# A change to a kernel

A Trainium2 kernel in raw Bass. Each change is traced through the code before it is run; then its result is given, and at the end why.

## The inputs

The reference program's inputs, by name, type and shape:

~~~text
L0_attn_x: float32 [4, 1024, 128]
L0_attn_wq: float32 [128, 32]
L0_attn_bq: float32 [32]
L0_attn_wqc: float32 [32, 0]
L0_attn_bqc: float32 [0]
L0_attn_wqr: float32 [128, 128]
L0_attn_bqr: float32 [128]
L0_attn_wkv: float32 [128, 32]
L0_attn_bkv: float32 [32]
L0_attn_wkr: float32 [128, 128]
L0_attn_bkr: float32 [128]
L0_attn_wkc: float32 [32, 0]
L0_attn_bkc: float32 [0]
L0_attn_wv: float32 [32, 128]
L0_attn_bv: float32 [128]
L0_attn_wo: float32 [128, 128]
L0_attn_bo: float32 [128]
L0_ffn_ln_scale: float32 [128]
L0_ffn_ln_bias: float32 [128]
L0_ffn_gate_w: float32 [8, 128]
L0_ffn_Wg: float32 [8, 128, 256]
L0_ffn_Wu: float32 [8, 128, 256]
L0_ffn_Wd: float32 [8, 256, 128]
L0_ffn_sWg: float32 [128, 256]
L0_ffn_sWu: float32 [128, 256]
L0_ffn_sWd: float32 [256, 128]
~~~

## The kernel

This version passes the check below. Parts that the changes do not touch are left out, as marked.

~~~python
from contextlib import ExitStack
import numpy as np
import concourse.bass as bass
from concourse import mybir
F32 = mybir.dt.float32
F32R = mybir.dt.float32r
BF16 = mybir.dt.bfloat16
I32 = mybir.dt.int32
ALU = mybir.AluOpType
ACT = mybir.ActivationFunctionType
AX_X = mybir.AxisListType.X
P = 128
B, S, E = 4, 1024, 128
H, HD = 16, 8
DC = 32
NE, INTER = 8, 256
EPS = 1e-5
SCALE = HD ** -0.5
NEG = -3.0e38
CT = 512
NT = CT // P
CHUNKS = B * S // CT
PAIRS = CHUNKS // 2
GH = 4
NG = H // GH
G = B * NG
# ... lines 27 to 33 left out
TOKENS = B * S
PICKS = 2 * TOKENS
REGION = TOKENS + P
# ... lines 37 to 40 left out
COL_W, COL_ID = P, P + 1
PAIR_T = 2 * NT
T_RANK, T_BASE, T_EDGE, T_UPTO, T_TILE, T_DUMP = 0, 64, 128, 160, 224, 296
# ... lines 44 to 46 left out
def wait(eng, sem, value):
    if not isinstance(value, int) or value > 0:
        eng.wait_ge(sem, value)
# ... lines 50 to 92 left out
JOIN = 5
def wide_items(g):
# ... lines 95 to 97 left out
    nxt = [("max", 1, i) for i in range(0 if g == 0 else EARLY, NM)] if g + 1 < G else []
    neg = [("neg", 1, 0)] if g + 1 < G else []
    early = [("max", 2, i) for i in range(EARLY)] if g + 2 < G else []
# ... lines 101 to 105 left out
    slots, at = [[] for _ in range(GH * NS)], 0
    for i, item in enumerate(seq):
        at = max(at, i * (GH * NS - 1) // max(N_ITEMS, len(seq)))
        if item[0] == "out":
            at = max(at, GH * (LAG + 2 + (0 if item[2] else HALF0 - 1)))
        slots[at].append(item)
    return slots
N_ITEMS = NM + 1 + 2
FIRST_T = 40
# ... lines 115 to 122 stand in the diff
    return g // NG - 1
def side_items(g, slot):
    q = side_pair(g)
    places = {**SIDE, **LAST_SIDE} if q == PAIRS - 2 else SIDE
    return [(kind, q) for kind, at in places.items()
            if q >= 0 and at == (g % NG, slot) and (kind != "base" or q == 0) and (kind != "count" or q == PAIRS - 2)]
def units():
# ... lines 130 to 140 left out
def out_parts():
    first = UNITS.index(("tile", LEFT_P + 2, 0))
    plan = [[("sum", 0)], [("stats", 0)], [("shift", 0), ("sum", 1)], [("stats", 1)], [("shift", 1), ("sum", 2), ("row", 0)],
            [("stats", 2)]]
    return {first + i: parts for i, parts in enumerate(plan)}
# ... lines 146 to 149 left out
def wide_order():
    order, n = [], 0
    for g in range(-1, G):
        for slot, items in enumerate(wide_items(g)):
            for kind, off, which in items:
                order.append((g, slot, kind, g + off, which, n))
# ... lines 156 to 163 left out
def block_kernel(nc, x_d, wq_d, wqs_d, bq_d, wk_d, wks_d, bk_d, wkv_d, bkv_d, wv_d, bv_d, wo_d, bo_d,
# ... lines 165 to 174 left out
    with ExitStack() as top:
        ps = top.enter_context(nc.psum_tensor("ps", [P, 8, CT], F32))
# ... lines 177 to 261 left out
        with ExitStack() as one:
# ... lines 263 to 280 left out
            rest = sb(one, "rest", [P, 2, 2, CT])
            parts = sb(one, "parts", [P, 2, 2, 3, CT], BF16)
# ... lines 283 to 299 left out
            mid_ok = sem(one, "mid_ok")
# ... lines 301 to 306 left out
            B_XT, B_C, B_V = 0, 5, 6
# ... lines 308 to 433 left out
            def _(dve):
                def stats(j, p):
                    c = 2 * j + p
                    dve.wait_ge(x_ok[p], DMA * (j + 1))
                    ln_stats(dve, ln, 3 * c, x1[:, p], st1[:, p], mv1[:, p], ve1[:, p])
# ... lines 439 to 477 left out
            def _(pe):
                def turn(c, p):
# ... lines 480 to 515 left out
        x_rows = sb(top, "x_rows", [P, 2, NT, E])
# ... lines 517 to 521 left out
        def xs(q):
            return xs_last if q == PAIRS - 1 else xs_early
        st = sb(top, "stats", [P, 2, 2, NT, 6])
        mv = sb(top, "mean_var", [P, 2, CHUNKS, NT, 2])
        ve = sb(top, "var_eps", [P, 2, CHUNKS, NT])
# ... lines 527 to 534 left out
        base_lg = sb(top, "base_logits", [P, NE])
# ... lines 536 to 538 left out
        lg = sb(top, "logits", [P, PAIR_T, NE])
        ex = sb(top, "exps", [P, PAIR_T, NE])
        pr = sb(top, "probs", [P, PAIR_T, NE])
        tmp = sb(top, "scratch", [P, PAIR_T, NE])
        oh = sb(top, "onehot", [P, 2, PAIR_T, NE])
        oh_b = sb(top, "picked", [P, 2, PAIR_T, NE], BF16)
        seen = sb(top, "seen", [P, PAIRS + 1, NE], BF16)
        sc = sb(top, "scalars", [P, 8, PAIR_T])
# ... lines 547 to 550 left out
        def at_rows(c):
            return (at_even, at_odd)[c // 2 % 2][:, c % 2]
# ... lines 553 to 560 left out
        proj_kept = sem(top, "proj_kept")
        ln_ok = [sem(top, f"ln_ok{k}") for k in range(2)]
# ... lines 563 to 565 left out
        mid_ok = sem(top, "mid_ok3")
# ... lines 567 to 575 left out
        rt = sem(top, "route")
        ex_ok = sem(top, "ex_ok")
        ranked = sem(top, "ranked")
        counted = sem(top, "counted")
        sent = sem(top, "sent")
        lg_ok = sem(top, "lg_ok")
        R1, R2, R3 = 3, 22, 5
        RT = R1 + R2 + R3
# ... lines 584 to 598 left out
        def scattered(q):
            return DMA * 2 * PAIR_T * q
# ... lines 601 to 606 left out
        def row_ids(pool, q):
            if q < PAIRS - 1:
                wait(pool, sent, scattered(q))
# ... lines 610 to 612 left out
        def root(pool, k, c):
            pool.wait_ge(ln_ok[k], 3 * c + 3)
            nc.gpsimd.tensor_tensor(rstd[:, k, c], ve[:, k, c], neghalf[:], ALU.pow).then_inc(rstd_ok[k], 1)
# ... lines 616 to 619 left out
        def scatter(pool, q, k, t):
            if k == 0 and t == 0:
                pool.wait_ge(rt, RT * (q + 1))
                pool.wait_ge(ids_ok, 2 * (q + 1))
                pool.wait_ge(copied, DMA * 2 * (q + 1))
            nc.gpsimd.indirect_dma_start(
                out=xs_d, out_offset=bass.IndirectOffsetOnAxis(ap=pos[:, q, k, t:t + 1], axis=0),
                in_=xs(q)[:, t // NT, k, t % NT], in_offset=None).then_inc(sent, DMA)
        def normalize(act, k, c, src, out, ts):
            if ts[0] == 0:
                act.wait_ge(shifted[k], c + 1)
                if k == 1 and c // 2 < PAIRS - 1:
                    wait(act, sent, scattered(c // 2))
            for t in ts:
                last = act.activation(out[:, t], src[:, t], ACT.Identity, scale=rstd[:, k, c, t:t + 1],
# ... lines 635 to 637 left out
        def norm_rows(act, c, ts):
            normalize(act, 1, c, x_rows[:, c % 2], xs(c // 2)[:, c % 2, 0, :, 0:E], ts)
        def keep_at(act, c, bank):
            act.wait_ge(at_turned, c + 1)
            wait(act, projected, c - 1)
            act.activation(x1T[:, c % 2], ps[:, bank], ACT.Copy).then_inc(at_kept, 1)
        def keep_proj(act, c, bank):
            act.wait_ge(projected, c + 1)
            act.activation(at_rows(c).rearrange("p t e -> p (t e)"), ps[:, bank], ACT.Copy).then_inc(proj_kept, 1)
        def keep_xf(act, c, bank):
            act.wait_ge(xf_turned, c + 1)
            wait(act, logits_ok, c - 1)
            wait(act, xf_out[c % 2], DMA * (c // 2))
            act.activation(xfT[:, c % 2], ps[:, bank], ACT.Copy).then_inc(xfT_ok, 1)
        def exps(act, q):
            act.wait_ge(rt, RT * q + R1)
            act.activation(ex[:], lg[:], ACT.Exp).then_inc(ex_ok, 1)
        def prepare(dve):
# ... lines 656 to 658 left out
            v.tensor_copy(bo_hi[:], bo_all[:]).then_inc(set_up, 1)
            dve.wait_ge(set_up, 3)
            v.tensor_copy(bo2[0:1], bo_all[0:1]).then_inc(set_up, 1)
            v.tensor_tensor(bo2[32:33], bo_all[32:33], bo_hi[32:33], ALU.subtract).then_inc(set_up, 1)
            v.tensor_scalar(gate_s[:], gate[:], cols[:, 4:5], None, ALU.mult).then_inc(set_up, 1)
            v.tensor_copy(lnb_all[:], cols[:, 5:6].to_broadcast([P, P])).then_inc(set_up, 1)
            v.memset(seen[:, 0], 0.0).then_inc(set_up, 1)
# ... lines 666 to 688 stand in the diff
                                   ALU.mult).then_inc(shifted[k], 1)
        def add_mid(dve, c):
            dve.wait_ge(normed[0], c + 1)
            dve.wait_ge(at_in[c % 2], DMA * AT_DMAS * (c // 2 + 1))
            v.tensor_tensor(x_rows[:, c % 2], x_rows[:, c % 2], at_rows(c), ALU.add).then_inc(mid_ok, 1)
        def row_var_of(dve, q):
            two = slice(2 * q, 2 * q + 2)
            a = rr2[:, 0].rearrange("p (c t) -> p c t", c=2)
            dve.wait_ge(rstd_ok[1], 2 * q + 2)
            wait(dve, row_root, q)
            v.tensor_tensor(a, rstd[:, 1, two], rstd[:, 1, two], ALU.mult).then_inc(row_var, 1)
            dve.wait_ge(row_var, 3 * q + 1)
            v.tensor_tensor(a, a, mv[:, 1, two, :, 1], ALU.mult).then_inc(row_var, 1)
            dve.wait_ge(row_var, 3 * q + 2)
            v.tensor_scalar_add(rr2[:, 0], rr2[:, 0], EPS).then_inc(row_var, 1)
        def each(a):
            return a.unsqueeze(2).to_broadcast([P, PAIR_T, NE])
        rank = tab[:, T_RANK:T_RANK + PAIR_T * NE].rearrange("p (t e) -> p t e", e=NE)
        region = tab[:, T_BASE:T_BASE + PAIR_T * NE].rearrange("p (t e) -> p t e", e=NE)
        def scaled(dve, c, bank):
            i = slice(c % 2 * NT, (c % 2 + 1) * NT)
            dve.wait_ge(logits_ok, c + 1 if c < CHUNKS - 2 else CHUNKS)
# ... lines 711 to 778 stand in the diff
            if q == PAIRS - 1:
                dve.wait_ge(counted, 2)
            v.tensor_tensor(pr[:], ps[:, bank, 0:PAIR_T * NE].rearrange("p (t e) -> p t e", e=NE), region,
                            ALU.add).then_inc(rt, 1)
            dve.wait_ge(rt, n + 1)
            v.tensor_tensor(tmp[:], oh[:, 0], pr[:], ALU.mult).then_inc(rt, 1)
            v.tensor_tensor(ex[:], oh[:, 1], pr[:], ALU.mult).then_inc(rt, 1)
            dve.wait_ge(rt, n + 2)
            v.reduce_max(pos[:, q, 0], tmp[:], AX_X).then_inc(rt, 1)
            dve.wait_ge(rt, n + 3)
            v.reduce_max(pos[:, q, 1], ex[:], AX_X).then_inc(rt, 1)
        def turn_at(pe, c, bank):
            pe.wait_ge(wide_used, att_ready(c))
            for t in range(NT):
                last = nc.tensor.transpose(ps[:, bank, t * P:(t + 1) * P], at_rows(c)[:, t], identf[:])
            last.then_inc(at_turned, 1)
        def project(pe, c, bank):
            if c == 0:
                pe.wait_ge(set_up, 8)
            nc.tensor.matmul(ps[:, bank].rearrange("p (t e) -> p t e", e=E), ones_r[:],
                             bo2[:].unsqueeze(1).to_broadcast([P, NT, E]), start=True, stop=False)
# ... lines 800 to 804 left out
        def turn_xf(pe, c, bank):
            pe.wait_ge(normed[1], c + 1)
            for t in range(NT):
                last = nc.tensor.transpose(ps[:, bank, t * P:(t + 1) * P], xs(c // 2)[:, c % 2, 0, t, 0:E], identf[:])
# ... lines 809 to 818 left out
        def ranks(pe, q, bank):
            if q == 0:
                pe.wait_ge(built, 3)
            pe.wait_ge(rt, RT * q + R1 + 17)
# ... lines 823 to 831 left out
        with ExitStack() as two:
# ... lines 833 to 939 left out
            B_XT, B_ONE, B_Y, B_HT = 0, 1, 6, 7
            B_ROWS, B_PROJ = (B_Y, B_HT), (B_ONE, B_XT)
            MORE_AT = 2 * PAIR_T * NE
            LAST = PAIRS - 1
            A, Z = CHUNKS - 2, CHUNKS - 1
# ... lines 945 to 1182 left out
            def _(act):
# ... lines 1184 to 1188 left out
                def rows_of(c):
                    return xf_in[:, c] if c < A else xfT[:, c % 2]
                def x_high(c):
                    if c < A:
# ... lines 1193 to 1195 left out
                    wait(act, sh_up, 2 * (c - 1))
                    act.activation(x_hi[:, c % 2], rows_of(c), ACT.Copy).then_inc(x_hi_ok, 1)
                def side(g, slot):
                    q, r = side_pair(g), g % NG
                    if q < 0:
                        return
                    for p, _, at, kind, _, _, _ in of_group(g):
                        if at == slot and kind in ("turn", "project", "xf"):
                            for i in range(2):
                                keep = {"turn": keep_at, "project": keep_proj, "xf": keep_xf}[kind]
                                keep(act, 2 * q + i, bank_of(p) + i)
                    for i in range(2):
                        c, t = 2 * q + i, slot - 24 - 6 * i
                        if r == 1 and 0 <= t < NT:
# ... lines 1210 to 1216 stand in the diff
                for g in range(G):
                    for s in range(NS):
                        width = sum(n for _, _, n, _ in STEPS[s][1])
                        wait(act, pv_done, NS * g + s - PTN + 1)
                        for hh in range(GH):
                            n = GH * NS * g + GH * s + hh
                            act.wait_ge(score_ready, n + 1)
# ... lines 1224 to 1236 left out
                def norm_proj(c):
                    normalize(act, 0, c, ps[:, B_PROJ[c % 2]].rearrange("p (t e) -> p t e", e=E), at_rows(c), range(NT))
                def keep_hi(q):
                    act.wait_ge(xt_turned, q + 1)
                    wait(act, gu_ok, 2 * (q - 1))
# ... lines 1242 to 1247 left out
                def keep_y(q):
# ... lines 1249 to 1251 left out
                    for i in range(2):
                        act.activation(yt[:, q % TILE_RING, i], ps[:, B_Y, P * i:P * (i + 1)], ACT.Copy,
                                       scale=xt[:, q % TILE_RING, i, COL_W:COL_W + 1]).then_inc(y_kept, 1)
# ... lines 1255 to 1269 left out
                def out_norm(c):
                    wait(act, yo_ok, c - 3)
# ... lines 1272 to 1310 left out
            def _(dve):
                v.memset(ps[:, B_O, :], 0.0).then_inc(zeroed, 1)
                def join(g, n):
                    base = JOIN * g
# ... lines 1315 to 1318 left out
                    v.reduce_max(fours[:], slots(FULL_AT, (4, 4), (1, 4)), AX_X).then_inc(joined, 1)
                    to = slots(1, (TOP_AT - 1, 2), (1, 3))
                    v.tensor_tensor(to, to, slots(28, (3, 2), (4, 3)), ALU.max).then_inc(joined, 1)
                    dve.wait_ge(joined, base + 2)
                    to = slots(2, (TOP_AT - 2, 2), (1, 2))
                    v.tensor_tensor(to, to, slots(33, (-3, 2), (4, 2)), ALU.max).then_inc(joined, 1)
                    dve.wait_ge(joined, base + 3)
                    to = slots(3, (TOP_AT - 3, 2))
                    v.tensor_tensor(to, to, slots(38, (-9, 2)), ALU.max).then_inc(joined, 1)
                    dve.wait_ge(joined, base + 4)
                    v.tensor_tensor(slots(4, (1, 4)), slots(TOP_AT + 3, (-1, 4)), fours[:], ALU.max).then_inc(joined, 1)
                def first_tiles(bank):
# ... lines 1331 to 1335 left out
                    v.tensor_tensor(over[:, :, 0:full], ps[0:1, bank, 0:NE].unsqueeze(2).to_broadcast([1, NE, full]),
                                    edge.unsqueeze(1).to_broadcast([1, NE, full]), ALU.is_ge).then_inc(first_table, 1)
# ... lines 1338 to 1341 left out
                    v.reduce_sum(n_tiles[:, 0], over[:, :, 0:full], AX_X).then_inc(first_table, 1)
                    dve.wait_ge(held_ok, 1)
                    v.reduce_sum(have[:, 0], over3[:, :, 0:full], AX_X).then_inc(held_ok, 1)
                    dve.wait_ge(first_table, 2)
                    v.tensor_tensor(upto[:], tab[0:1, T_UPTO:T_UPTO + NE * NE].rearrange("p (a b) -> p a b", b=NE),
                                    n_tiles[:, 0].unsqueeze(1).to_broadcast([1, NE, NE]), ALU.mult).then_inc(first_table, 1)
                    dve.wait_ge(first_table, 3)
                    v.reduce_sum(n_tiles[:, 1], upto[:], AX_X).then_inc(first_table, 1)
                    v.memset(used[:, 2, NE:NE + 1], 0.0).then_inc(first_table, 1)
                    dve.wait_ge(first_table, 4)
                    v.tensor_tensor(le[:, 0], n_tiles[:, 1].unsqueeze(1).to_broadcast(by_e),
                                    number.unsqueeze(2).to_broadcast(by_e), ALU.is_le).then_inc(first_table, 1)
                    v.tensor_scalar(used[:, 0, 0:NE], n_tiles[:, 1], float(FIRST_T), None, ALU.min).then_inc(first_table, 1)
                    v.tensor_tensor(used[:, 1, 0:NE], n_tiles[:, 1], n_tiles[:, 0], ALU.subtract).then_inc(first_table, 1)
                    dve.wait_ge(first_table, 6)
                    v.reduce_sum(tl[:, 0], le[:, 0], AX_X).then_inc(first_table, 1)
                    v.tensor_tensor(le[:, 1], le[:, 0], n_tiles[:, 0].unsqueeze(1).to_broadcast(by_e), ALU.mult).then_inc(first_table, 1)
                    dve.wait_ge(first_table, 9)
                    v.tensor_scalar(w_at[:, 0:FIRST_T], tl[:, 0], float(NE - 1), 2.0 * INTER, ALU.min, ALU.mult).then_inc(first_table, 1)
                    v.scalar_tensor_tensor(tl[:, 2], tl[:, 0], float(REGION // P), number, ALU.mult, ALU.add).then_inc(first_table, 1)
                    v.tensor_scalar(used[:, 1, 0:NE], used[:, 1, 0:NE], float(FIRST_T), None, ALU.min).then_inc(first_table, 1)
                    dve.wait_ge(first_table, 10)
                    v.reduce_sum(tl[:, 1], le[:, 1], AX_X).then_inc(first_table, 1)
                    dve.wait_ge(first_table, 14)
                    v.tensor_tensor(tl[:, 3], tl[:, 2], tl[:, 1], ALU.subtract).then_inc(first_table, 1)
                    dve.wait_ge(first_table, 15)
                    v.tensor_scalar(row_at[:, 0:FIRST_T], tl[:, 3], float(P), None, ALU.mult).then_inc(first_table, 1)
                    v.tensor_tensor(used[:, 2, 0:NE], used[:, 0, 0:NE], used[:, 1, 0:NE], ALU.subtract).then_inc(first_table, 1)
                def item(p, kind, g, which, n):
                    odd = p % 2
                    if kind == "logits0":
# ... lines 1373 to 1379 stand in the diff
                        keep_base(dve, bank_of(p))
                    elif kind == "count":
                        first_tiles(bank_of(p))
                    elif kind == "max":
                        dve.wait_ge(wide_ready, n + 1)
                        if which == 0:
                            wait(dve, split, 5 * (g - 1))
# ... lines 1387 to 1395 left out
                    elif kind == "out":
# ... lines 1397 to 1399 left out
                        v.reciprocal(r, o[:, :, :, HD]).then_inc(recip_ok, 1)
                        dve.wait_ge(recip_ok, 2 * g + which + 1)
                        cols_of = slice(GH * HD * (g % NG), GH * HD * (g % NG + 1))
                        v.tensor_tensor(at_rows(2 * (g // NG) + which)[:, :, cols_of].rearrange("p t (h d) -> p t h d", d=HD),
                                        o[:, :, :, 0:HD], r.unsqueeze(3).to_broadcast([P, NT, GH, HD]),
                                        ALU.mult).then_inc(wide_used, 1)
                def side(g, slot):
                    q, at = side_pair(g), (g % NG, slot)
                    if q < 0:
# ... lines 1409 to 1418 stand in the diff
                    if at == (2, 0):
# ... lines 1420 to 1442 stand in the diff
                for g in range(G):
                    if g == G - 1:
                        dve.wait_ge(late_in, DMA * LATE)
                        for i, es in enumerate((slice(0, 5), slice(5, NE + 1))):
                            v.tensor_copy(w_hi[:, es], w_gu[:, es]).then_inc(hi_ok, 1)
                            dve.wait_ge(hi_ok, i + 1)
                            v.tensor_tensor(w_lo[:, es], w_gu[:, es], w_hi[:, es], ALU.subtract).then_inc(lo_ok, 1)
                    items = of_group(g)
# ... lines 1451 to 1457 stand in the diff
                    v.tensor_tensor(x_lo[:, c % 2], xf_in[:, c] if c < A else xfT[:, c % 2], x_hi[:, c % 2],
                                    ALU.subtract).then_inc(x_lo_ok, 1)
                x_low(0)
                item(len(WIDE), *WIDE[-1][2:])
                def out_sum(c):
                    dve.wait_ge(sh_kept, c + 1)
                    for k in range(2):
                        dve.wait_ge(y_got[CHUNKS * k + c], DMA)
                        wait(dve, z_ok, (2 * c + 1) * k)
                        v.tensor_tensor(shared[:, c], shared[:, c], y_in[c][:, k], ALU.add).then_inc(z_ok, 1)
                def out_row(c):
                    dve.wait_ge(normed2, c + 1)
                    dve.wait_ge(mid_back, DMA * CHUNKS)
                    v.tensor_tensor(x_mid[:, c], yn[:, c % 4], x_mid[:, c], ALU.add).then_inc(yo_ok, 1)
                def out_stats(c):
# ... lines 1473 to 1476 left out
                    for t in range(NT):
                        last = v.bn_stats(st2[:, c, t], summed_rows(c)[:, t])
                    last.then_inc(ln2, 1)
                    dve.wait_ge(ln2, 3 * c + 1)
                    for t in range(NT):
                        last = v.bn_aggr(mv2[:, c, t], st2[:, c, t])
                    last.then_inc(ln2, 1)
                    dve.wait_ge(ln2, 3 * c + 2)
                    v.tensor_scalar_add(ve2[:, c], mv2[:, c, :, 1], EPS).then_inc(ln2, 1)
                def out_shift(c):
                    dve.wait_ge(rstd2_ok, c + 1)
                    v.scalar_tensor_tensor(nb2[:, c], mv2[:, c, :, 0], -1.0, rstd2[:, c], ALU.mult, ALU.mult).then_inc(shifted2, 1)
                def gated(u, c, i):
                    dve.wait_ge(sh_up, 2 * c + i + 1)
                    dve.wait_ge(sh_silu, 2 * c + i + 1)
                    if u >= 2:
                        read_by(dve, u - 2)
# ... lines 1494 to 1500 stand in the diff
                def destination(q):
                    r = q % TILE_RING
                    dve.wait_ge(xt_in[r], DMA * 2 * (q // TILE_RING + 1))
                    if q >= TILE_RING:
                        dve.wait_ge(y_sent[r], y_sent_until(r, q - TILE_RING))
                    v.scalar_tensor_tensor(dump[:, r], xt[:, r, :, COL_ID], float(PICKS), tab[:, T_DUMP + 2 * q:T_DUMP + 2 * q + 2],
                                           ALU.is_ge, ALU.mult).then_inc(dump_ok, 1)
                    dve.wait_ge(dump_ok, q + 1)
                    v.tensor_tensor(to[:, r], dump[:, r], xt[:, r, :, COL_ID], ALU.add).then_inc(to_ok, 1)
                def tile_h(u, q):
# ... lines 1511 to 1513 left out
                    v.tensor_tensor(hu[:, u % 2].rearrange("p (i n) -> p i n", i=2),
                                    gs[:, u % 2].rearrange("p (i n) -> p i n", i=2), ps[:, b:b + 2, INTER:],
                                    ALU.mult).then_inc(h_ok, 1)
                def keep_hT(q):
                    dve.wait_ge(h_turned, q + 1)
                    wait(dve, y_made, q - 1)
                    v.tensor_copy(hT[:, q % 2], ps[:, B_HT]).then_inc(hT_ok, 1)
                def late_tiles(part):
# ... lines 1522 to 1524 left out
                    region_at = tab[0:1, T_BASE:T_BASE + NE].unsqueeze(1).to_broadcast([1, 2, NE])
                    count = ps[0:1, B_ONE, MORE_AT:MORE_AT + NE]
                    all_ends = ends.rearrange("p a b -> p (a b)")
                    tl2 = tl[:, :, 0:LATE_T]
                    if part == 0:
# ... lines 1530 to 1532 left out
                        v.tensor_tensor(pad_at[:], count, tab[0:1, T_BASE:T_BASE + NE], ALU.add).then_inc(pad_ok, 1)
                        v.tensor_tensor(over[:], count.unsqueeze(2).to_broadcast([1, NE, TOKENS // P]),
                                        edge.unsqueeze(1).to_broadcast([1, NE, TOKENS // P]), ALU.is_gt).then_inc(late_table, 1)
                        dve.wait_ge(late_table, 1)
                        v.reduce_sum(have[:, 1], over[:], AX_X).then_inc(late_table, 1)
                        v.tensor_tensor(segs[:, 0], have[:, 0], used[:, 2, 0:NE], ALU.subtract).then_inc(late_table, 1)
                        dve.wait_ge(late_table, 2)
                        v.tensor_tensor(segs[:, 1], have[:, 1], have[:, 0], ALU.subtract).then_inc(late_table, 1)
                        dve.wait_ge(late_table, 4)
                        v.tensor_tensor(upto2, tab[0:1, T_UPTO:T_UPTO + NE * NE].rearrange("p (a b) -> p a b", b=NE)
                                        .unsqueeze(1).to_broadcast([1, 2, NE, NE]),
                                        segs.unsqueeze(2).to_broadcast([1, 2, NE, NE]), ALU.mult).then_inc(late_table, 1)
                        dve.wait_ge(late_table, 5)
                        v.reduce_sum(ends, upto2, AX_X).then_inc(late_table, 1)
                    if part == 1:
                        dve.wait_ge(late_table, 6)
                        v.tensor_scalar(ends[:, 1], ends[:, 1], ends[:, 0, NE - 1:NE], None, ALU.add).then_inc(late_table, 1)
                        dve.wait_ge(late_table, 7)
                        v.tensor_tensor(le3[:, 0], all_ends.unsqueeze(1).to_broadcast(by_s),
                                        number.unsqueeze(2).to_broadcast(by_s), ALU.is_le).then_inc(late_table, 1)
                        v.tensor_tensor(starts, have, ends, ALU.subtract).then_inc(late_table, 1)
                        dve.wait_ge(late_table, 8)
                        v.reduce_sum(tl2[:, 0], le3[:, 0], AX_X).then_inc(late_table, 1)
                        dve.wait_ge(late_table, 9)
                        v.scalar_tensor_tensor(row0[:, 0:2 * NE].rearrange("p (a b) -> p a b", a=2), starts, float(P), region_at,
                                               ALU.mult, ALU.add).then_inc(late_table, 1)
                        v.tensor_scalar(row0[:, 2 * NE:], ends[:, 1, NE - 1:NE], -float(P), float(SPARE), ALU.mult,
                                        ALU.add).then_inc(late_table, 1)
                    if part == 2:
                        dve.wait_ge(late_table, 10)
                        v.scalar_tensor_tensor(tl2[:, 1], le3[:, 0, :, NE - 1], -float(NE), tl2[:, 0], ALU.mult,
                                               ALU.add).then_inc(late_table, 1)
                        dve.wait_ge(late_table, 12)
                        v.tensor_tensor(row_step, row0[:, 1:], row0[:, 0:2 * NE], ALU.subtract).then_inc(late_table, 1)
                        dve.wait_ge(late_table, 13)
                        v.tensor_scalar(w_at[:, FIRST_T:], tl2[:, 1], float(NE - 1), 2.0 * INTER, ALU.min,
                                        ALU.mult).then_inc(late_table, 1)
                        dve.wait_ge(late_table, 14)
                        v.tensor_tensor(le3[:, 1], le3[:, 0], row_step.unsqueeze(1).to_broadcast(by_s),
                                        ALU.mult).then_inc(late_table, 1)
                        dve.wait_ge(late_table, 16)
                        v.reduce_sum(tl2[:, 2], le3[:, 1], AX_X).then_inc(late_table, 1)
                        dve.wait_ge(late_table, 17)
                        v.scalar_tensor_tensor(row_at[:, FIRST_T:], tl2[:, 2], row0[:, 0:1], tab[0:1, T_DUMP:T_DUMP + LATE_T],
                                               ALU.add, ALU.add).then_inc(late_table, 1)
                def chain(u):
                    if u == 1:
                        rows_stats(A)
                    if u == 2:
                        shift(dve, 0, A)
                        rows_stats(Z)
                    if u == 3:
# ... lines 1585 to 1610 stand in the diff
                        late_tiles(0)
                    if u == 18:
                        late_tiles(1)
                    if u == 19:
                        late_tiles(2)
                for u, (kind, n, i) in enumerate(UNITS):
                    if kind == "tile":
# ... lines 1618 to 1631 left out
                    for what, c in OUT_PARTS.get(u, ()):
                        {"sum": out_sum, "stats": out_stats, "shift": out_shift, "row": out_row}[what](c)
# ... lines 1634 to 1652 left out
            def _(pe):
                def reuse(p):
# ... lines 1655 to 1659 left out
                    elif kind == "project":
                        pe.wait_ge(proj_kept, 2 * g + 2)
                    elif kind == "xf":
                        pe.wait_ge(xfT_ok, 2 * g + 2)
                    elif kind == "logits0":
                        pe.wait_ge(lg_ok, 2 * g + 1)
                    elif kind == "logits1":
                        pe.wait_ge(lg_ok, 2 * g + 2)
# ... lines 1668 to 1895 left out
def route_tables():
    e, k = np.arange(NE), np.arange(TILES)
    parts = (np.tile(NE - e, PAIR_T), np.tile(REGION * e, PAIR_T), P * np.arange(TOKENS // P),
# ... lines 1899 to 1930 left out
~~~

## The check

Each version is built for the chip and then run in the instruction-level simulator with its race detector on. The run must end, and the outputs must be finite and agree with the reference within bounds. A version can fail by a data race, a semaphore race, a deadlock, NaN or inf, wrong values, a read of memory that it has not written, or a refusal by the build. The simulator fills memory that was never written with NaN and refuses most reads of bytes that still belong to an earlier tile.

## Change 1, to the kernel above

~~~diff
--- before.py
+++ after.py
@@ -115,8 +115,10 @@
 FIRST_P = FIRST_T // 2
 NP = TILES // 2
 LATE_T = TILES - FIRST_T
-SIDE = {"base": (0, 24), "turn": (0, 32), "project": (1, 0), "xf": (2, 36), "logits0": (3, 4), "logits1": (3, 8), "ranks": (3, 28), "count": (3, 30)}
-LAST_SIDE = {"logits0": (3, 0), "logits1": (3, 2), "ranks": (3, 13), "count": (3, 15)}
+SIDE = {"base": (0, 24), "turn": (0, 32), "project": (1, 0), "xf": (2, 36), "logits0": (3, 0), "logits1": (3, 2), "ranks": (3, 28), "count": (3, 30)}
+LAST_SIDE = {"ranks": (3, 13), "count": (3, 15)}
+ROUTED = {10: (0, 1), 12: (2, 3), 14: (4,), 15: (5,), 17: (6, 7), 19: (8, 9), 21: (10, 11), 23: (12, 13), 25: (14, 15), 27: (16, 17),
+          28: (18,), 30: (19,), 32: (20, 21)}
 BANK_PAIRS = 2
 SENT = {(0, 3): (4, 2), (0, 4): (6, 2), (0, 5): (8, 2), (0, 6): (10, 1), (1, 3): (11, 2), (1, 4): (13, 1), (1, 5): (14, 2)}
 def side_pair(g):
@@ -666,23 +668,28 @@
         def keep_base(dve, bank):
             dve.wait_ge(base_ok, 1)
             v.tensor_copy(base_lg[:], ps[:, bank, 0:NE]).then_inc(base_ok, 1)
-        def stats(dve, k, c, src):
+        def stats(dve, k, c, src, parts):
             p = c % 2
-            for t in range(NT):
-                last = v.bn_stats(st[:, k, p, t], src[:, t])
-            last.then_inc(ln_ok[k], 1)
-            dve.wait_ge(ln_ok[k], 3 * c + 1)
-            for t in range(NT):
-                last = v.bn_aggr(mv[:, k, c, t], st[:, k, p, t])
-            last.then_inc(ln_ok[k], 1)
-            dve.wait_ge(ln_ok[k], 3 * c + 2)
-            v.tensor_scalar_add(ve[:, k, c], mv[:, k, c, :, 1], EPS).then_inc(ln_ok[k], 1)
-        def proj_stats(dve, c):
-            dve.wait_ge(proj_kept, c + 1)
-            stats(dve, 0, c, at_rows(c))
-        def mid_stats(dve, c):
-            dve.wait_ge(mid_ok, c + 1)
-            stats(dve, 1, c, x_rows[:, c % 2])
+            if 0 in parts:
+                for t in range(NT):
+                    last = v.bn_stats(st[:, k, p, t], src[:, t])
+                last.then_inc(ln_ok[k], 1)
+            if 1 in parts:
+                dve.wait_ge(ln_ok[k], 3 * c + 1)
+                for t in range(NT):
+                    last = v.bn_aggr(mv[:, k, c, t], st[:, k, p, t])
+                last.then_inc(ln_ok[k], 1)
+            if 2 in parts:
+                dve.wait_ge(ln_ok[k], 3 * c + 2)
+                v.tensor_scalar_add(ve[:, k, c], mv[:, k, c, :, 1], EPS).then_inc(ln_ok[k], 1)
+        def proj_stats(dve, c, parts):
+            if 0 in parts:
+                dve.wait_ge(proj_kept, c + 1)
+            stats(dve, 0, c, at_rows(c), parts)
+        def mid_stats(dve, c, parts):
+            if 0 in parts:
+                dve.wait_ge(mid_ok, c + 1)
+            stats(dve, 1, c, x_rows[:, c % 2], parts)
         def shift(dve, k, c):
             dve.wait_ge(rstd_ok[k], c + 1)
             v.scalar_tensor_tensor(nb[:, k, c], mv[:, k, c, :, 0], -1.0, rstd[:, k, c], ALU.mult,
@@ -711,68 +718,89 @@
             dve.wait_ge(row_root, c // 2 + 1)
             v.tensor_tensor(lg[:, i], ps[:, bank, c % 2 * NT * NE:(c % 2 + 1) * NT * NE].rearrange("p (t e) -> p t e", e=NE),
                             rr2[:, 1, i].unsqueeze(2).to_broadcast([P, NT, NE]), ALU.mult).then_inc(lg_ok, 1)
-        def route1(dve, q):
+        def route1(dve, q, ops):
             n = RT * q
-            dve.wait_ge(lg_ok, 2 * q + 2)
-            v.tensor_tensor(lg[:], lg[:], base_lg[:].unsqueeze(1).to_broadcast([P, PAIR_T, NE]), ALU.add).then_inc(rt, 1)
-            dve.wait_ge(rt, n + 1)
-            v.reduce_max(sc[:, 0], lg[:], AX_X).then_inc(rt, 1)
-            dve.wait_ge(rt, n + 2)
-            v.tensor_tensor(lg[:], lg[:], each(sc[:, 0]), ALU.subtract).then_inc(rt, 1)
-        def route2_a(dve, q):
+            for i in ops:
+                if i == 0:
+                    dve.wait_ge(lg_ok, 2 * q + 2)
+                    v.tensor_tensor(lg[:], lg[:], base_lg[:].unsqueeze(1).to_broadcast([P, PAIR_T, NE]), ALU.add).then_inc(rt, 1)
+                if i == 1:
+                    dve.wait_ge(rt, n + 1)
+                    v.reduce_max(sc[:, 0], lg[:], AX_X).then_inc(rt, 1)
+                if i == 2:
+                    dve.wait_ge(rt, n + 2)
+                    v.tensor_tensor(lg[:], lg[:], each(sc[:, 0]), ALU.subtract).then_inc(rt, 1)
+        def route2(dve, q, ops):
             n = RT * q + R1
-            dve.wait_ge(ex_ok, q + 1)
-            v.reduce_sum(sc[:, 1], ex[:], AX_X).then_inc(rt, 1)
-            dve.wait_ge(rt, n + 1)
-            v.reciprocal(sc[:, 1], sc[:, 1]).then_inc(rt, 1)
-            dve.wait_ge(rt, n + 2)
-            v.tensor_tensor(pr[:], ex[:], each(sc[:, 1]), ALU.mult).then_inc(rt, 1)
-            dve.wait_ge(rt, n + 3)
-            v.reduce_max(sc[:, 2], pr[:], AX_X).then_inc(rt, 1)
-            dve.wait_ge(rt, n + 4)
-            v.tensor_tensor(tmp[:], pr[:], each(sc[:, 2]), ALU.is_equal).then_inc(rt, 1)
-        def route2_b(dve, q):
-            n = RT * q + R1
-            dve.wait_ge(rt, n + 5)
-            v.tensor_tensor(tmp[:], tmp[:], rank, ALU.mult).then_inc(rt, 1)
-            dve.wait_ge(rt, n + 6)
-            v.reduce_max(sc[:, 3], tmp[:], AX_X).then_inc(rt, 1)
-            dve.wait_ge(rt, n + 7)
-            v.tensor_tensor(oh[:, 0], tmp[:], each(sc[:, 3]), ALU.is_equal).then_inc(rt, 1)
-            dve.wait_ge(rt, n + 8)
-            v.scalar_tensor_tensor(pr[:], oh[:, 0], -2.0, pr[:], ALU.mult, ALU.add).then_inc(rt, 1)
-            dve.wait_ge(rt, n + 9)
-            v.reduce_max(sc[:, 4], pr[:], AX_X).then_inc(rt, 1)
-        def route2_c(dve, q):
-            n = RT * q + R1
-            dve.wait_ge(rt, n + 10)
-            v.tensor_tensor(tmp[:], pr[:], each(sc[:, 4]), ALU.is_equal).then_inc(rt, 1)
-            dve.wait_ge(rt, n + 11)
-            v.tensor_tensor(tmp[:], tmp[:], rank, ALU.mult).then_inc(rt, 1)
-            dve.wait_ge(rt, n + 12)
-            v.reduce_max(sc[:, 5], tmp[:], AX_X).then_inc(rt, 1)
-            dve.wait_ge(rt, n + 13)
-            v.tensor_tensor(oh[:, 1], tmp[:], each(sc[:, 5]), ALU.is_equal).then_inc(rt, 1)
-            dve.wait_ge(rt, n + 14)
-            v.tensor_tensor(oh_b[:, q % 2], oh[:, 0], oh[:, 1], ALU.add).then_inc(rt, 1)
-            dve.wait_ge(rt, n + 15)
-            v.reduce_sum(sc[:, 6], oh_b[:, q % 2].rearrange("p t e -> p e t"), AX_X).then_inc(rt, 1)
-        def route2_d(dve, q):
-            n = RT * q + R1
-            dve.wait_ge(rt, n + 16)
-            v.tensor_tensor(seen[:, q + 1], seen[:, q], sc[:, 6], ALU.add).then_inc(rt, 1)
-            v.tensor_tensor(sc[:, 7], sc[:, 2], sc[:, 4], ALU.add).then_inc(rt, 1)
-            dve.wait_ge(rt, n + 18)
-            v.tensor_scalar_add(sc[:, 7], sc[:, 7], EPS).then_inc(rt, 1)
-            dve.wait_ge(rt, n + 19)
-            v.reciprocal(sc[:, 7], sc[:, 7]).then_inc(rt, 1)
-            dve.wait_ge(rt, n + 20)
-            if q < PAIRS - 1:
-                wait(dve, sent, scattered(q))
-            for k in range(2):
-                v.tensor_tensor(xs(q)[:, :, k, :, COL_W],
-                                sc[:, 2 + 2 * k].rearrange("p (c t) -> p c t", c=2),
-                                sc[:, 7].rearrange("p (c t) -> p c t", c=2), ALU.mult).then_inc(rt, 1)
+            for i in ops:
+                if i == 0:
+                    dve.wait_ge(ex_ok, q + 1)
+                    v.reduce_sum(sc[:, 1], ex[:], AX_X).then_inc(rt, 1)
+                if i == 1:
+                    dve.wait_ge(rt, n + 1)
+                    v.reciprocal(sc[:, 1], sc[:, 1]).then_inc(rt, 1)
+                if i == 2:
+                    dve.wait_ge(rt, n + 2)
+                    v.tensor_tensor(pr[:], ex[:], each(sc[:, 1]), ALU.mult).then_inc(rt, 1)
+                if i == 3:
+                    dve.wait_ge(rt, n + 3)
+                    v.reduce_max(sc[:, 2], pr[:], AX_X).then_inc(rt, 1)
+                if i == 4:
+                    dve.wait_ge(rt, n + 4)
+                    v.tensor_tensor(tmp[:], pr[:], each(sc[:, 2]), ALU.is_equal).then_inc(rt, 1)
+                if i == 5:
+                    dve.wait_ge(rt, n + 5)
+                    v.tensor_tensor(tmp[:], tmp[:], rank, ALU.mult).then_inc(rt, 1)
+                if i == 6:
+                    dve.wait_ge(rt, n + 6)
+                    v.reduce_max(sc[:, 3], tmp[:], AX_X).then_inc(rt, 1)
+                if i == 7:
+                    dve.wait_ge(rt, n + 7)
+                    v.tensor_tensor(oh[:, 0], tmp[:], each(sc[:, 3]), ALU.is_equal).then_inc(rt, 1)
+                if i == 8:
+                    dve.wait_ge(rt, n + 8)
+                    v.scalar_tensor_tensor(pr[:], oh[:, 0], -2.0, pr[:], ALU.mult, ALU.add).then_inc(rt, 1)
+                if i == 9:
+                    dve.wait_ge(rt, n + 9)
+                    v.reduce_max(sc[:, 4], pr[:], AX_X).then_inc(rt, 1)
+                if i == 10:
+                    dve.wait_ge(rt, n + 10)
+                    v.tensor_tensor(tmp[:], pr[:], each(sc[:, 4]), ALU.is_equal).then_inc(rt, 1)
+                if i == 11:
+                    dve.wait_ge(rt, n + 11)
+                    v.tensor_tensor(tmp[:], tmp[:], rank, ALU.mult).then_inc(rt, 1)
+                if i == 12:
+                    dve.wait_ge(rt, n + 12)
+                    v.reduce_max(sc[:, 5], tmp[:], AX_X).then_inc(rt, 1)
+                if i == 13:
+                    dve.wait_ge(rt, n + 13)
+                    v.tensor_tensor(oh[:, 1], tmp[:], each(sc[:, 5]), ALU.is_equal).then_inc(rt, 1)
+                if i == 14:
+                    dve.wait_ge(rt, n + 14)
+                    v.tensor_tensor(oh_b[:, q % 2], oh[:, 0], oh[:, 1], ALU.add).then_inc(rt, 1)
+                if i == 15:
+                    dve.wait_ge(rt, n + 15)
+                    v.reduce_sum(sc[:, 6], oh_b[:, q % 2].rearrange("p t e -> p e t"), AX_X).then_inc(rt, 1)
+                if i == 16:
+                    dve.wait_ge(rt, n + 16)
+                    v.tensor_tensor(seen[:, q + 1], seen[:, q], sc[:, 6], ALU.add).then_inc(rt, 1)
+                if i == 17:
+                    v.tensor_tensor(sc[:, 7], sc[:, 2], sc[:, 4], ALU.add).then_inc(rt, 1)
+                if i == 18:
+                    dve.wait_ge(rt, n + 18)
+                    v.tensor_scalar_add(sc[:, 7], sc[:, 7], EPS).then_inc(rt, 1)
+                if i == 19:
+                    dve.wait_ge(rt, n + 19)
+                    v.reciprocal(sc[:, 7], sc[:, 7]).then_inc(rt, 1)
+                if i == 20:
+                    dve.wait_ge(rt, n + 20)
+                    if q < PAIRS - 1:
+                        wait(dve, sent, scattered(q))
+                if i in (20, 21):
+                    k = i - 20
+                    v.tensor_tensor(xs(q)[:, :, k, :, COL_W],
+                                    sc[:, 2 + 2 * k].rearrange("p (c t) -> p c t", c=2),
+                                    sc[:, 7].rearrange("p (c t) -> p c t", c=2), ALU.mult).then_inc(rt, 1)
         def route3(dve, q, bank):
             n = RT * q + R1 + R2
             dve.wait_ge(ranked, q + 1)
@@ -1210,7 +1238,7 @@
                             normalize(act, 0, c, at_rows(c), at_rows(c), [t])
                         if r == 2 and 0 <= t < NT:
                             norm_rows(act, c, [t])
-                    if (r, slot) == (3, 4 if q == LAST - 1 else 12):
+                    if (r, slot) == (3, 4 if q == LAST - 1 else 9):
                         exps(act, q)
                     if (g, slot) == (G - 1, 36):
                         x_high(0)
@@ -1373,7 +1401,8 @@
                         scaled(dve, 2 * g, bank_of(p))
                     elif kind == "logits1":
                         scaled(dve, 2 * g + 1, bank_of(p))
-                        route1(dve, g)
+                        if g == LAST - 1:
+                            route1(dve, g, range(3))
                     elif kind == "ranks":
                         route3(dve, g, bank_of(p))
                     elif kind == "base":
@@ -1409,10 +1438,10 @@
                         return
                     if at == (0, 8) and q == 0:
                         prepare(dve)
-                    if at == (1, 6):
-                        proj_stats(dve, 2 * q)
-                    if at == (1, 12):
-                        proj_stats(dve, 2 * q + 1)
+                    if g % NG == 1 and slot in (6, 8, 10):
+                        proj_stats(dve, 2 * q, (slot // 2 - 3,))
+                    if g % NG == 1 and slot in (10, 12, 14):
+                        proj_stats(dve, 2 * q + 1, (slot // 2 - 5,))
                     if at == (1, 22):
                         shift(dve, 0, 2 * q)
                         shift(dve, 0, 2 * q + 1)
@@ -1420,23 +1449,28 @@
                         add_mid(dve, 2 * q)
                     if at == (2, 2):
                         add_mid(dve, 2 * q + 1)
-                    if at == (2, 4):
-                        mid_stats(dve, 2 * q)
-                    if at == (2, 8):
-                        mid_stats(dve, 2 * q + 1)
+                    if g % NG == 2 and slot in (4, 6, 8):
+                        mid_stats(dve, 2 * q, (slot // 2 - 2,))
+                    if g % NG == 2 and slot in (8, 10, 12):
+                        mid_stats(dve, 2 * q + 1, (slot // 2 - 4,))
                     if at == (2, 20):
                         shift(dve, 1, 2 * q)
                         shift(dve, 1, 2 * q + 1)
                         row_var_of(dve, q)
-                    routes = (5, 6, 8, 10) if q == LAST - 1 else (15, 17, 20, 22)
-                    if at == (3, routes[0]):
-                        route2_a(dve, q)
-                    if at == (3, routes[1]):
-                        route2_b(dve, q)
-                    if at == (3, routes[2]):
-                        route2_c(dve, q)
-                    if at == (3, routes[3]):
-                        route2_d(dve, q)
+                    if g % NG == NG - 1 and q < LAST - 1:
+                        if slot in (4, 6, 8):
+                            route1(dve, q, (slot // 2 - 2,))
+                        if slot in ROUTED:
+                            route2(dve, q, ROUTED[slot])
+                    if g == G - 1:
+                        if slot == 5:
+                            route2(dve, q, range(0, 5))
+                        if slot == 6:
+                            route2(dve, q, range(5, 10))
+                        if slot == 8:
+                            route2(dve, q, range(10, 16))
+                        if slot == 10:
+                            route2(dve, q, range(16, 22))
                 for p, e in enumerate(WIDE):
                     if e[0] == -1 and e[5] >= IN_ONE:
                         item(p, *e[2:])
@@ -1451,7 +1485,7 @@
                     for slot in range(GH * NS):
                         side(g, slot)
                         for p, _, at, *rest in items:
-                            if at == slot:
+                            if at + (2 if rest[0] == "ranks" and g < G - 1 else 0) == slot:
                                 item(p, *rest)
                 def x_low(c):
                     dve.wait_ge(x_hi_ok, c + 1)
@@ -1494,7 +1528,7 @@
                     v.tensor_tensor(hu[:, u % 2], gs[:, u % 2], ps[:, slot_bank(u) + 1], ALU.mult).then_inc(sh_hu, 1)
                 def rows_stats(c):
                     dve.wait_ge(projected, c + 1)
-                    stats(dve, 0, c, ps[:, B_PROJ[c % 2]].rearrange("p (t e) -> p t e", e=E))
+                    stats(dve, 0, c, ps[:, B_PROJ[c % 2]].rearrange("p (t e) -> p t e", e=E), range(3))
                 def keep_lo(q):
                     dve.wait_ge(t_hi_ok, q + 1)
                     v.tensor_tensor(t_lo[:, q % 2], ps[:, B_XT, 0:2 * P], t_hi[:, q % 2], ALU.subtract).then_inc(t_lo_ok, 1)
@@ -1585,26 +1619,26 @@
                         shift(dve, 0, Z)
                         add_mid(dve, A)
                     if u == 4:
-                        mid_stats(dve, A)
+                        mid_stats(dve, A, range(3))
                         add_mid(dve, Z)
                     if u == 5:
                         shift(dve, 1, A)
-                        mid_stats(dve, Z)
+                        mid_stats(dve, Z, range(3))
                     if u == 6:
                         shift(dve, 1, Z)
                         row_var_of(dve, LAST)
                     if u == 10:
                         scaled(dve, A, B_ONE)
                         scaled(dve, Z, B_ONE)
-                        route1(dve, LAST)
+                        route1(dve, LAST, range(3))
                     if u == 11:
-                        route2_a(dve, LAST)
+                        route2(dve, LAST, range(0, 5))
                     if u == 12:
-                        route2_b(dve, LAST)
+                        route2(dve, LAST, range(5, 10))
                     if u == 13:
-                        route2_c(dve, LAST)
+                        route2(dve, LAST, range(10, 16))
                     if u == 14:
-                        route2_d(dve, LAST)
+                        route2(dve, LAST, range(16, 22))
                     if u == 16:
                         route3(dve, LAST, B_ONE)
                     if u == 17:
~~~

### Trace

1. Hunks in order.
 - Constants: `SIDE` moves logits0 and logits1 to (3, 0) and (3, 2). `LAST_SIDE` keeps only ranks and count. New `ROUTED` maps slots to route2 operation numbers.
 - `stats`, `proj_stats`, `mid_stats`: gain `parts`; buffers `st`, `mv`, `ve`; semaphores `ln_ok`, `proj_kept`, `mid_ok`.
 - `route1`, `route2`: each operation is selected by number; buffers `lg`, `sc`, `ex`, `pr`, `tmp`, `oh`, `oh_b`, `seen`, `xs`; semaphores `rt`, `lg_ok`, `ex_ok`, `sent`.
 - Scalar engine: `exps` for early pairs goes from slot 12 to slot 9.
 - `item`: logits1 calls `route1` only for `g == LAST - 1`.
 - `side` on the vector queue: stats spread over slots 6 to 14 and 4 to 12; route1 at 4, 6, 8; route2 by `ROUTED`; group G-1 has its own slots.
 - Item loop: ranks is taken two slots later when `g < G - 1`.
 - `rows_stats` and `chain`: full ranges passed.

2. Numbers. `CHUNKS` = 4·1024/512 = 8, `PAIRS` = 4, `NG` = 4, `G` = 16, so `LAST` = 3. `side_pair(g)` = g // 4 - 1 gives q = 0 for groups 4 to 7, q = 1 for 8 to 11, q = 2 for 12 to 15. The early route schedule, `g % NG == NG - 1 and q < LAST - 1`, therefore holds in groups 7 and 11. Group 3 has q = -1 and returns. `R1, R2, R3 = 3, 22, 5`, so `RT` = 30.

3. Do the split statistics still count correctly? In group 5, q = 0: slot 6 does part 0 of chunk 0 (`ln_ok[0]` = 1), slot 8 waits 1 and makes it 2, slot 10 waits 2 and makes it 3, then part 0 of chunk 1 makes it 4. Slots 12 and 14 wait `3 * c + 1` = 4 and `3 * c + 2` = 5. In slot 10 the chunk 0 call precedes the chunk 1 call in the source, so the count belongs to the right chunk. Chunks 0 and 1 use different `p` of `st`. The mid path has the same shape at 4 to 12, ending before the shift at 20. The last-pair calls pass `range(3)`, which restores the whole body. Nothing is lost here.

4. Does route1 see its logits? In group 7 `scaled` runs as an item at slots 0 and 2 and each call increments `lg_ok`. Operation 0 at slot 4 waits `2 * q + 2` = 2, which both calls have supplied by then. Operations 0, 1, 2 at slots 4, 6, 8 take `rt` to 1, 2, 3 with waits 1 and 2 between. The activation at slot 9 waits `RT * q + R1` = 3. For q = 2, logits1 passes `g == LAST - 1`, since the item's third argument is the pair, so route1 still runs there. The earlier logits need `xfT` kept at slot 36 of the preceding group; tensor-side lines are left out, but the vector side is consistent.

5. Operation coverage of `ROUTED`: 10:(0,1), 12:(2,3), 14:(4), 15:(5), 17:(6,7), 19:(8,9), 21:(10,11), 23:(12,13), 25:(14,15), 27:(16,17), 28:(18), 30:(19), 32:(20,21). All 22 operations appear once and in order. The waits inside run from n + 1 upward and match: operation 16 waits n + 16, operation 18 waits n + 18. The count after slot 27 is 3 + 18 = 21.

6. Can the tensor engine start ranks? `pe.wait_ge(rt, RT * q + R1 + 17)` is 20 for q = 0, met by operation 16 at slot 27. The matmul placed at slot 28 can therefore be issued, and `ranked` can reach 1. What the ranks matmuls read of this pair's route2 results, `oh_b`, is written by operation 14, so the early start itself is sound.

7. Where does route3 fall relative to route2? The item loop reads:
`side(g, slot)` and then `if at + (2 if rest[0] == "ranks" and g < G - 1 else 0) == slot: item(p, *rest)`.
Entries are (g, slot, kind, ...), so `at` is 28 and `rest[0]` is the kind. Ranks runs at slot 30, after `side(7, 30)`, which has done operation 19. Operations 20 and 21 are only issued by `side(7, 32)`. Slot 32 exists, since side work is placed as far as slot 36. So route3 comes before the last two route2 operations on the same vector queue.

8. Does route3 tolerate that? Its lines: `n = RT * q + R1 + R2`, which is 25 for q = 0, then `dve.wait_ge(ranked, q + 1)`, then `v.tensor_tensor(pr[:], ...).then_inc(rt, 1)`, then `dve.wait_ge(rt, n + 1)`, which asks for 26. Before it, `rt` holds 3 for route1 plus 20 for operations 0 to 19, that is 23. The first route3 instruction makes 24. The wait for 26 stands on the vector queue itself.

9. Could anything else supply the missing two? The shown increments of `rt` are route1 (3), route2 (22) and route3 (5), which add up exactly to `RT` = 30, and all are vector instructions. The two that are missing are operations 20 and 21, queued behind the wait. The Trainium skill describes the vector queue as strict FIFO, so they cannot pass it. Scatter on the pool waits `RT * (q + 1)` = 30 and also never starts.

10. Does the same order hold elsewhere? In group 15 the shift is 0, ranks is at slot 13 from `LAST_SIDE`, and operations 16 to 21 finish at slot 10. In the last pair, `u == 14` precedes `u == 16`. The fault is confined to groups 7 and 11, and group 7 meets it first.

11. Other effects of the two-slot delay. A vector item in slots 28 or 29 that needs the bank pair held by ranks could also stall. The wide sequence depends on left-out constants, so this is not decided. It would also be a stall, not a different kind of failure. `pr`, `tmp` and `ex` reuse in route3 follows the route2 readers in program order with `rt` waits, and operations 20 and 21 read only `sc`, so no overwrite comes with the inversion.

12. Weighing. The counts of steps 3 to 6 hold up to slot 30 of group 7, and no earlier unordered access was found in the printed lines. At that slot the vector engine waits for `rt` = 26 with 24 reached and the remaining increments behind it in its own queue. This holds on every schedule. The forecast is a hang, as the vector queue stops and the engines that depend on it stop after it.

Verdict before the run: it deadlocks (chance of passing: 3 in 100).

### Result

The version deadlocked.

~~~text
DeadlockException: Deadlock detected!
simulate(): machine quiescent with 15 timeline(s) still parked — deadlock:
  Core 0: DVE waits for an instruction of its own.
  The program has branches, so an instruction said to be still to come may never run.
  Core 0: DVE is stuck at I-5912 (TensorTensor, kernel.py:812): route (Sem163) is 24 and must be >= 26. DVE I-5912 (TensorTensor, kernel.py:812)
~~~

## Trying a fix

Steps 7 to 9 found it: route3's wait at line 812 asks `route` for 26, with 24 reached, before operations 20 and 21 at slot 32. Both must precede the slot 30 item. Moving them leaves ranks and its bank pair at the change's slot.

~~~diff
--- before.py
+++ after.py
@@ -119,5 +119,5 @@
 LAST_SIDE = {"ranks": (3, 13), "count": (3, 15)}
 ROUTED = {10: (0, 1), 12: (2, 3), 14: (4,), 15: (5,), 17: (6, 7), 19: (8, 9), 21: (10, 11), 23: (12, 13), 25: (14, 15), 27: (16, 17),
-          28: (18,), 30: (19,), 32: (20, 21)}
+          28: (18,), 30: (19, 20, 21)}
 BANK_PAIRS = 2
 SENT = {(0, 3): (4, 2), (0, 4): (6, 2), (0, 5): (8, 2), (0, 6): (10, 1), (1, 3): (11, 2), (1, 4): (13, 1), (1, 5): (14, 2)}
~~~

`side` runs before the items of its slot, so `rt` is 25 when route3 starts and its first instruction makes 26, in groups 7 and 11 alike. Operation 20 may now wait for `sent` at slot 30 of group 11, later than the original slot 22. Group 7 already reached slot 30, which speaks for the delayed ranks item. The remaining risk is a later fault in left-out lines that the hang hid. Chance of passing: 88 in 100.

The patched version passed the check.

The pass confirms that issuing operations 20 and 21 before route3 cures the fault; the patched version was not run on a chip. It gives up only the spreading of 19, 20 and 21 over two slots, and adds no wait. The forecast's "`rt` is 25" and "makes 26, in groups 7 and 11 alike" hold for group 7; in group 11, with q = 1, the counts are 55 and 56. No other printed place needs mending.

## Why change 1 failed

A wait on a count can end only if the increments that it still needs are not queued behind it on the same in-order engine. That follows from the code's counts, with the Trainium skill's page on PSUM, which calls the VectorE queue strict FIFO. Before the change, `route2_d` ran at slot 22 and ranks at 28.

A chip would be harmed as well: by the same in-order queue the wait never ends (not run).

The trace in hindsight. The forecast was right, and by the real cause. Steps 7 and 8 decided it, and step 9 closed off any other source of the two increments. Step 10's limit of the fault to groups 7 and 11 holds too.

Step 11 left the bank-pair stall undecided, resting on left-out lines; the patched version keeps the two-slot delay, so its pass settles that doubt for the simulator. Step 4 rested on left-out tensor lines for the logits' readiness, and the pass bears it out there.

To carry over. When operations that feed a counting semaphore are spread over slots of an in-order engine, compare the slot of each with the slot of every wait on the same engine whose count needs it, after any delay added to either. Where the two share a slot, compare the order in which the code issues them there.
